# A change to a kernel

A Trainium2 kernel in raw Bass. Each change is traced through the code before it is run; then its result is given, and at the end why.

## The inputs

From the reference program:

~~~python
kernel_name = 'mk_audio_tower_d2_tok_audfeat4096_r4_3700bc'
~~~

The reference program's inputs, by name, type and shape:

~~~text
x: float32 [16, 64, 2048]
L0_tok_conv_in_w: float32 [128, 64, 7]
L0_tok_dw_w: float32 [128, 1, 5]
L0_tok_dw_b: float32 [128]
L0_tok_pw_w: float32 [128, 128, 1]
L0_tok_gn1_w: float32 [128]
L0_tok_gn1_b: float32 [128]
L0_tok_gn2_w: float32 [128]
L0_tok_gn2_b: float32 [128]
L0_attn_Wq: float32 [4096, 1024]
L0_attn_Wk: float32 [1024, 1024]
L0_attn_Wv: float32 [1024, 1024]
L0_attn_Wo: float32 [1024, 4096]
L0_ffn_route_w: float32 [8, 1024]
L0_ffn_A: float32 [8, 16, 1024]
L0_ffn_Bw: float32 [8, 1024, 16]
L1_ffn_W: float32 [1024, 1024]
L1_ffn_b: float32 [1024]
L1_ffn_Wq: float32 [256, 1024]
L1_ffn_Wk: float32 [256, 1024]
L1_ffn_A: float32 [8, 16, 1024]
L1_ffn_Bm: float32 [8, 1024, 16]
~~~

## The kernel

This version passes the check below. Parts that the changes do not touch are left out, as marked.

~~~python
from contextlib import ExitStack
import concourse.bass as bass
from concourse import mybir
F32 = mybir.dt.float32
F32R = mybir.dt.float32r
I32 = mybir.dt.int32
ALU = mybir.AluOpType
ACT = mybir.ActivationFunctionType
AX = mybir.AxisListType
P = 128
NB = 16
C_IN = 64
# ... lines 13 to 25 left out
        self.engine, self.sem, self.base, self.n = engine, sem, base, 0
# ... lines 27 to 40 left out
def landing(nc, ctx, name, shape):
    with nc.sbuf_tensor(f"{name}_raw", shape, F32) as raw:
        pass
    return raw, ctx.enter_context(nc.sbuf_tensor(name, shape, F32R))
# ... lines 45 to 76 left out
class WeightStage:
    def __init__(self, nc, ctx, w_qkv):
        self.w_qkv = w_qkv
        self.buffers = [ctx.enter_context(nc.sbuf_tensor(f"at_wstage{i}", [P, L], F32)) for i in range(2)]
        self.landed = [ctx.enter_context(nc.semaphore(f"at_w_staged{i}")) for i in range(2)]
    def load(self, sp, g, j):
        src = self.w_qkv[bass.ds(g, 1), TILE_AT[j], :, :].rearrange("a p n -> (a p) n")
        sp.dma_start(self.buffers[j % 2][:, :], src).then_inc(self.landed[j % 2], 16)
class QuarterRows:
    LINKS = 3 * QB + 1 + RSQRT_LINKS + 1
    UNITS = 2 * QB
    def __init__(self, nc, ctx, h, ident):
        def sb(n, shape, dt=F32):
            return ctx.enter_context(nc.sbuf_tensor(f"qr_{n}", shape, dt))
        def sem(n):
            return ctx.enter_context(nc.semaphore(f"qr_{n}"))
# ... lines 93 to 147 left out
def conv_stage(nc, h, ident, ones_mean, x, conv_w, dw_w, chan, pw_wT, rows, w_stage):
# ... lines 149 to 154 left out
    with ExitStack() as ctx:
        def sb(name, shape, dt=F32):
            return ctx.enter_context(nc.sbuf_tensor(name, shape, dt))
        def sem(name):
            return ctx.enter_context(nc.semaphore(name))
# ... lines 160 to 178 left out
        sp = ctx.enter_context(nc.psum_tensor("cv_sp", [P, BANK], F32))
# ... lines 180 to 208 left out
        with nc.Block() as block:
# ... lines 210 to 305 left out
            def _(dve):
# ... lines 307 to 310 left out
                def head(n, i, chunks):
                    link = Links(dve, head_done[n], i * HEAD_LINKS)
                    for c, src in enumerate(chunks):
# ... lines 314 to 318 left out
                    link(dve.bn_aggr(mv[:, n, :], st[n][:, 0:len(chunks), :]))
# ... lines 320 to 441 left out
def attention_stage(nc, h, ident, w_o, rope, rows, w_stage, next_rstd, next_shift):
    ROPED = TILES - 1
    with ExitStack() as ctx:
        def sb(name, shape, dt=F32):
            return ctx.enter_context(nc.sbuf_tensor(name, shape, dt))
        def sem(name):
            return ctx.enter_context(nc.semaphore(name))
        def psum(name):
            return ctx.enter_context(nc.psum_tensor(name, [P, BANK], F32))
# ... lines 451 to 528 left out
        with nc.Block() as block:
# ... lines 530 to 557 left out
            def _(act):
                def split_w(s, j):
                    act.wait_ge(w_stage.landed[j % 2], (s * (TILES // 2) + j // 2 + 1) * 16)
# ... lines 561 to 902 left out
class Rows:
    LINKS = 3 + RSQRT_LINKS + 1
    def __init__(self, nc, ctx, name, h, ident, split=True):
        def sb(n, shape, dt=F32):
            return ctx.enter_context(nc.sbuf_tensor(f"{name}_{n}", shape, dt))
        def sem(n):
            return ctx.enter_context(nc.semaphore(f"{name}_{n}"))
# ... lines 910 to 1013 left out
class Weight:
    CHUNK = 1024
    def __init__(self, nc, ctx, name, src):
        self.name, self.src, self.n = name, src, src.shape[1]
        self.chunks = -(-self.n // self.CHUNK)
        self.raw, self.lo = landing(nc, ctx, f"{name}_lo", [P, self.n])
        self.landed = [ctx.enter_context(nc.semaphore(f"{name}_landed{c}")) for c in range(self.chunks)]
# ... lines 1021 to 1027 left out
    def load(self, sp):
        for c in range(self.chunks):
            sp.dma_start(self.raw[:, self.cols(c)], self.src[:, self.cols(c)]).then_inc(self.landed[c], 16)
    def load_again(self, sp, landed):
        for c in range(self.chunks):
            sp.dma_start(self.raw[:, self.cols(c)], self.src[:, self.cols(c)]).then_inc(landed, 16)
    def high(self, act, chunks=None):
        for c in range(self.chunks) if chunks is None else chunks:
            act.wait_ge(self.landed[c], 16)
            act.copy(self.hi[:, self.cols(c)], self.raw[:, self.cols(c)]).then_inc(self.hi_done, 1)
    def low(self, e, chunks=None):
        for c in range(self.chunks) if chunks is None else chunks:
            e.wait_ge(self.hi_done, c + 1)
            cols = self.cols(c)
            e.tensor_tensor(self.lo[:, cols], self.raw[:, cols], self.hi[:, cols].bitcast(F32), ALU.subtract)\
             .then_inc(self.lo_done, 1)
    def ready(self, pe):
        pe.wait_ge(self.lo_done, self.chunks)
EXPERTS = 8
RANK = 16
ER = EXPERTS * RANK
ROUTED = ER + EXPERTS
TOP_K = 6
HALF = L // 2
FREQS = HALF // 2
LAGS = HALF // 2
FT = FREQS // P
class ScreenTables:
    def __init__(self, nc, ctx, f_dram, c_dram, staging):
        self.f_hi = ctx.enter_context(nc.sbuf_tensor("sc_fhi", [P, KT // 2, 2, FREQS], F32R))
        self.c_hi = ctx.enter_context(nc.sbuf_tensor("sc_chi", [P, FT, LAGS], F32R))
        self.landed = ctx.enter_context(nc.semaphore("sc_tables_landed"))
        self.rounded = ctx.enter_context(nc.semaphore("sc_tables_rounded"))
        self.f_dram, self.c_dram = f_dram, c_dram
        self.f_raw, self.c_raw = staging[:, 0:KT // 2 * L], staging[:, KT // 2 * L:KT // 2 * L + FT * HALF]
    LOADS = KT // 2 + 1
    ROUNDS = KT // 2 + 2
    def load(self, sp):
        for k in range(KT // 2):
            cols = slice(k * L, (k + 1) * L)
            sp.dma_start(self.f_raw[:, cols], self.f_dram[:, cols]).then_inc(self.landed, 16)
        sp.dma_start(self.c_raw, self.c_dram[:, FT * HALF:2 * FT * HALF]).then_inc(self.landed, 16)
    def round(self, pool):
        pool.wait_ge(self.landed, 16 * self.LOADS)
        for k in range(KT // 2):
            odd = self.f_raw[:, k * L:(k + 1) * L].rearrange("p (a j s) -> p a j s", a=2, s=2)[:, :, :, 1]
            pool.tensor_copy(self.f_hi[:, k, :, :], odd).then_inc(self.rounded, 1)
        lags = self.c_raw.rearrange("p (k n) -> p k n", n=HALF)
        pool.tensor_copy(self.c_hi[:, :, 0:LAGS - 1], lags[:, :, 0:LAGS - 1]).then_inc(self.rounded, 1)
        pool.tensor_copy(self.c_hi[:, :, LAGS - 1:LAGS], lags[:, :, HALF - 1:HALF]).then_inc(self.rounded, 1)
class RowTables:
    def __init__(self, nc, ctx):
        def table(n):
            return ctx.enter_context(nc.sbuf_tensor(f"rt_{n}", [P, NB], F32))
        self.rstd, self.shift, self.gain = table("rstd"), table("shift"), table("gain")
        self.scale, self.bias = table("scale"), table("bias")
class TileStats:
    AFTER = 1 + RSQRT_LINKS + 1
    def __init__(self, nc, ctx, name, h):
        def sb(n, shape):
            return ctx.enter_context(nc.sbuf_tensor(f"{name}_{n}", shape, F32))
        self.h = h
        self.st, self.mv = sb("st", [P, NB, 2, 6]), sb("mv", [P, NB, 2])
        self.var, self.tmp, self.dummy = sb("var", [P, NB]), sb("tmp", [P, NB]), sb("dummy", [P, 1])
        self.taken = ctx.enter_context(nc.semaphore(f"{name}_taken"))
        self.aggregated = ctx.enter_context(nc.semaphore(f"{name}_aggregated"))
        self.chain = ctx.enter_context(nc.semaphore(f"{name}_chain"))
    def take(self, dve, t, link=None):
        for c in range(2):
            last = dve.bn_stats(self.st[:, t, c, :], self.h[:, t, c * BANK:(c + 1) * BANK])
        if link:
            link(last)
        else:
            last.then_inc(self.taken, 1)
    def aggregate(self, dve, t):
        dve.wait_ge(self.taken, t + 1)
        if t:
            dve.wait_ge(self.aggregated, t)
        dve.memset(self.dummy[:, :], 0.0)
        dve.bn_aggr(self.mv[:, t, :], self.st[:, t, :, :]).then_inc(self.aggregated, 1)
    def normalizer(self, dve, link, variance, rstd, shift):
        link(dve.tensor_scalar(self.var[:, :], variance, EPS, None, ALU.add))
# ... lines 1110 to 1116 stand in the diff
    with ExitStack() as ctx:
        def sb(name, shape, dt=F32):
            return ctx.enter_context(nc.sbuf_tensor(name, shape, dt))
        def sem(name):
            return ctx.enter_context(nc.semaphore(name))
        f_hi, c_hi = tables.f_hi, tables.c_hi
        x_hi = [sb(f"sc_xhi{i}", [P, KT // 2, QT], F32R) for i in range(2)]
        power = sb("sc_power", [P, FT, QT], F32R)
        rows = RowsAhead(nc, ctx, "mx", h, ident, rstd, shift)
        b = sb("mx_b", [P, L])
        ar = sb("mx_ar", [P, KT * ROUTED])
        squares = sb("sc_squares", [P, 2, BANK])
        folded = [sb(f"sc_folded{i}", [P, HALF]) for i in range(2)]
        wh = sb("mx_wh", [P, ER])
        wt_sb = [sb(f"mx_wt{i}", [P, P]) for i in range(2)]
        logits = sb("mx_logits", [P, EXPERTS])
        best = sb("mx_best", [P, 8])
        at = sb("mx_at", [P, 8], mybir.dt.uint32)
        atf = sb("mx_atf", [P, 1])
        weight = sb("mx_weight", [P, EXPERTS])
        numbers = sb("mx_numbers", [P, EXPERTS])
        stats = TileStats(nc, ctx, "ts", h)
        most, least, zero_lag, lead = (sb(f"sc_{n}", [P, NB]) for n in ("most", "least", "zero", "lead"))
        bound = sb("sc_bound", [P, 2])
        bound_row = sb("sc_bound_row", [1, 2])
        pjb = ctx.enter_context(nc.psum_tensor("mx_pj", [P, BANK], F32))
        pj = pjb[:, 0:ROUTED]
        out = ctx.enter_context(nc.psum_tensor("mx_out", [P, 2, BANK], F32))
        fp = ctx.enter_context(nc.psum_tensor("sc_fp", [P, BANK], F32))
        wt = fp[:, 0:P]
        ri = ctx.enter_context(nc.psum_tensor("sc_ri", [P, 2, BANK], F32))
        ar_in, b_in, numbers_in = sem("mx_ar_in"), sem("mx_b_in"), sem("mx_numbers_in")
        pj_done, route = sem("mx_pj_done"), sem("mx_route")
        wh_done, wt_mm, wt_done = sem("mx_wh_done"), sem("mx_wt_mm"), sem("mx_wt_done")
        out_mm, added = sem("mx_out_mm"), sem("mx_added")
        fold_done, turned, hi_done = sem("sc_fold_done"), sem("sc_turned"), sem("sc_hi_done")
        spectrum, squared, powered = sem("sc_spectrum"), sem("sc_squared"), sem("sc_powered")
        corr_mm, topped, leads, bound_mm = sem("sc_corr_mm"), sem("sc_topped"), sem("sc_leads"), sem("sc_bound_mm")
        prime(nc, rows.sems + [pj_done, route, wh_done, wt_mm, wt_done, out_mm, added])
        ROUTE_LINKS = 5
        LAST = NB - 1
        def units_of(t):
            q, i = divmod(t, QB)
            return [(q - 1, i - 2)] if i >= 2 and q >= 1 else []
        HIGH_AT = {4: (qka, 0), 5: (qka, 1), 6: (qka, 2), 7: (qka, 3), 8: (qka, 4), 9: (bm, 0)}
        with nc.Block() as block:
            @block.sync
            def _(sp):
                sp.dma_start(ar[:, :], a_route).then_inc(ar_in, 16)
                sp.dma_start(numbers[:, :], experts).then_inc(numbers_in, 16)
                sp.dma_start(b[:, :], bw).then_inc(b_in, 16)
                tables.load(sp)
                qka.load(sp)
                bm.load(sp)
                sp.wait_ge(tables.rounded, tables.ROUNDS)
                w.load(sp)
            @block.gpsimd
            def _(pool):
                def powers(q, u):
                    pool.wait_ge(squared, q * FT + u + 1)
                    if q and u == 0:
                        pool.wait_ge(corr_mm, q)
                    pool.tensor_tensor(power[:, u, :], squares[:, 0, :], squares[:, 1, :], ALU.add).then_inc(powered, 1)
                tables.round(pool)
                for t in range(NB):
                    if t in HIGH_AT:
                        which, c = HIGH_AT[t]
                        which.low(pool, (c,))
                    for q, u in units_of(t):
                        powers(q, u)
                powers(QUARTERS - 1, 0)
                powers(QUARTERS - 1, 1)
            @block.scalar
            def _(act):
                def high(t):
                    act.wait_ge(turned, t + 1)
                    if t >= 2 * QB and t % QB == 0:
                        act.wait_ge(spectrum, (t // QB - 1) * FT)
                    act.copy(x_hi[t // QB % 2][:, :, t % QB * P:(t % QB + 1) * P],
                             fp[:, :].rearrange("p (k t) -> p k t", t=P)).then_inc(hi_done, 1)
# ... lines 1197 to 1226 left out
            def _(dve):
# ... lines 1228 to 1306 left out
                link(dve.tensor_scalar(flag[:, :], bound_row[:, 0:1], NO_WEIGHT, bound_row[:, 1:2], ALU.is_ge, ALU.mult))
# ... lines 1308 to 1392 left out
def delay_average(nc, held, ctx, h, ident, f_dram, g_dram, lags, rstd, shift):
    def sb(name, shape, dt=F32):
        return ctx.enter_context(nc.sbuf_tensor(name, shape, dt))
    fwd, inv = sb("da_fwd", [P, KT, L]), sb("da_inv", [P, KT, L])
# ... lines 1397 to 1406 left out
    tables = held.enter_context(nc.semaphore("da_tables"))
# ... lines 1408 to 1410 left out
    S = len(TURNS)
# ... lines 1412 to 1427 left out
            turn(act, t, "powerT", lambda: act.copy(xT[:, 0:5, :], tp[:, 0:5, :]))
            turn(act, t, "corr", lambda: act.copy(corr[:, :], mm[:, :, :].rearrange("p a n -> p (a n)")))
            turn(act, t, "exp", lambda: act.activation(
                weights[:, 0:TOP_K], best[:, 0:TOP_K], ACT.Exp, bias=minus[:, :], accum_out=total[:, :]))
            turn(act, t, "wT", lambda: act.copy(xT[:, :, :], tp[:, :, :]))
            turn(act, t, "w_spectrum", lambda: act.copy(ws[:, :, :], mm[:, :, :]))
            turn(act, t, "aT", lambda: act.copy(xT[:, :, :], tp[:, :, :]))
    def vector(dve):
        dve.wait_ge(tables, 48)
        dve.memset(power[:, KT // 2, :], 0.0).then_inc(cleared, 1)
        def product(out, a, b):
            return lambda: dve.tensor_tensor(out, a, b, ALU.mult)
        with dve.Fori(0, NB) as t:
            turn(dve, t, "re2", product(sq[:, 0, :], xs[:, 0, :], xs[:, 0, :]))
            turn(dve, t, "im2", product(sq[:, 1, :], xs[:, 1, :], xs[:, 1, :]))
            turn(dve, t, "power", lambda: dve.tensor_tensor(flat[:, 0:HALF], sq[:, 0, :], sq[:, 1, :], ALU.add))
            turn(dve, t, "power_0", lambda: dve.tensor_copy(flat[:, 0:1], sq[:, 0, 0:1]))
            turn(dve, t, "power_512", lambda: dve.tensor_copy(flat[:, HALF:HALF + 1], sq[:, 1, 0:1]))
            after(dve, done, t * S + TURNS.index("best"))
            dve.memset(dummy[:, :], 0.0)
            dve.max(best[:, :], corr[:, :]).then_inc(done, 1)
            after(dve, done, t * S + TURNS.index("at"))
            dve.memset(dummy[:, :], 0.0)
            dve.max_index(at[:, :], best[:, :], corr[:, :]).then_inc(done, 1)
            turn(dve, t, "at_f", lambda: dve.tensor_copy(at_f[:, :], at[:, :]))
            turn(dve, t, "minus", lambda: dve.tensor_scalar(minus[:, :], best[:, 0:1], -1.0, None, ALU.mult))
            turn(dve, t, "rtotal", lambda: dve.reciprocal(rtotal[:, :], total[:, :]))
            turn(dve, t, "weights", lambda: dve.tensor_scalar(
                weights[:, 0:TOP_K], weights[:, 0:TOP_K], rtotal[:, :], None, ALU.mult))
            for j in range(TOP_K):
                dst = spread if j == 0 else one
                turn(dve, t, "spread_0" if j == 0 else f"one_{j}", lambda: dve.tensor_scalar(
                    dst[:, :], lag_row[:, :], at_f[:, j:j + 1], weights[:, j:j + 1], ALU.is_equal, ALU.mult))
                if j:
                    turn(dve, t, f"spread_{j}", lambda: dve.tensor_tensor(
                        spread[:, :], spread[:, :], one[:, :], ALU.add))
            turn(dve, t, "rr", product(sq[:, 0, :], xs[:, 0, :], ws[:, 0, :]))
            turn(dve, t, "ii", product(sq[:, 1, :], xs[:, 1, :], ws[:, 1, :]))
            turn(dve, t, "re", lambda: dve.tensor_tensor(am[:, 0, :], sq[:, 0, :], sq[:, 1, :], ALU.add))
            turn(dve, t, "ir", product(sq[:, 0, :], xs[:, 1, :], ws[:, 0, :]))
            turn(dve, t, "ri", product(sq[:, 1, :], xs[:, 0, :], ws[:, 1, :]))
            turn(dve, t, "im", lambda: dve.tensor_tensor(am[:, 1, :], sq[:, 0, :], sq[:, 1, :], ALU.subtract))
            turn(dve, t, "re_0", product(am[:, 0, 0:1], xs[:, 0, 0:1], ws[:, 0, 0:1]))
            turn(dve, t, "re_512", product(am[:, 1, 0:1], xs[:, 1, 0:1], ws[:, 1, 0:1]))
            turn(dve, t, "added", lambda: dve.tensor_tensor(
                row(h, t), row(h, t), mm[:, :, :].rearrange("p a n -> p (a n)"), ALU.add))
    def tensor(pe):
        pe.wait_ge(tables, 48)
        def turned(t, name, src, tiles):
            after(pe, done, t * S + TURNS.index(name))
            for k in range(tiles):
                last = pe.transpose(tp[:, k, :], src[:, k * P:(k + 1) * P], ident[:, :])
            last.then_inc(done, 1)
        def transform(t, name, table, tiles):
            after(pe, done, t * S + TURNS.index(name))
            for c in range(2):
                for k in range(tiles):
                    last = pe.matmul(mm[:, c, :], xT[:, k, :], table[:, k, c * BANK:(c + 1) * BANK],
                                     start=(k == 0), stop=(k == tiles - 1))
            last.then_inc(done, 1)
        with pe.Fori(0, NB) as t:
            turned(t, "x_turned", xn, KT)
            transform(t, "x_dft", fwd, KT)
            turned(t, "power_turned", flat, KT // 2 + 1)
            transform(t, "corr_mm", inv, KT // 2 + 1)
            turned(t, "w_turned", spread, KT)
            transform(t, "w_dft", fwd, KT)
            turned(t, "a_turned", am[:, :, :].rearrange("p a n -> p (a n)"), KT)
            transform(t, "agg", inv, KT)
    return sync, scalar, vector, tensor, done, NB * S
def delay_stage(nc, average, h, after_it, flag, stats, qka, bm, w):
    sync, scalar, vector, tensor, done, turns = average
    with ExitStack() as ctx:
        again = ctx.enter_context(nc.semaphore("dl_again"))
        chain = ctx.enter_context(nc.semaphore("dl_chain"))
        high = ctx.enter_context(nc.semaphore("dl_high"))
        weights = (qka, bm)
        with nc.Block() as block:
            def only_zero(e):
                return e.value_load(flag[0:1, 0:1], min_val=0, max_val=1)
            @block.sync
            def _(sp):
                with sp.If(only_zero(sp) < 1):
                    sync(sp)
                    sp.wait_ge(chain, 2 * NB + stats.AFTER + 2)
                    for weight in (qka, bm, w):
                        weight.load_again(sp, again)
                    sp.wait_ge(again, 16 * (qka.chunks + bm.chunks + w.chunks))
            @block.tensor
            def _(pe):
                with pe.If(only_zero(pe) < 1):
                    tensor(pe)
            @block.vector
            def _(dve):
                with dve.If(only_zero(dve) < 1):
                    vector(dve)
                    after(dve, done, turns)
                    to = after_it
                    link = Links(dve, chain, 0)
                    for t in range(NB):
                        stats.take(dve, t, link)
                    for t in range(NB):
                        dve.memset(stats.dummy[:, :], 0.0)
                        link(dve.bn_aggr(stats.mv[:, t, :], stats.st[:, t, :, :]))
                    stats.normalizer(dve, link, stats.mv[:, :, 1], to.scale, to.bias)
                    link(dve.memset(to.gain[:, :], 1.0))
                    link(dve.memset(to.shift[:, :], 0.0))
                    assert link.n == 2 * NB + stats.AFTER + 2
                    n = 0
                    for weight in weights:
                        for c in range(weight.chunks):
                            n += 1
                            dve.wait_ge(high, n)
                            cols = weight.cols(c)
                            dve.tensor_tensor(weight.lo[:, cols], weight.raw[:, cols],
                                              weight.hi[:, cols].bitcast(F32), ALU.subtract)
            @block.scalar
            def _(act):
                with act.If(only_zero(act) < 1):
                    scalar(act)
                    act.wait_ge(again, 16 * (qka.chunks + bm.chunks + w.chunks))
                    for weight in weights:
                        for c in range(weight.chunks):
                            cols = weight.cols(c)
                            act.copy(weight.hi[:, cols], weight.raw[:, cols]).then_inc(high, 1)
DK = 32
QK = EXPERTS * DK
QKA = 2 * QK + ER
class RowsScaled(Rows):
    def __init__(self, nc, ctx, name, h, ident, tables):
        super().__init__(nc, ctx, name, h, ident)
        self.tables = tables
        self.grown = ctx.enter_context(nc.semaphore(f"{name}_grown"))
        self.sems.append(self.grown)
    def normalize(self, act, group, i):
        t = group * GROUP + i
        after(act, self.turned, t)
        act.activation(self.xn[:, :], row(self.h, t), ACT.Identity, bias=self.tables.bias[:, bass.ds(t, 1)],
                       scale=self.tables.scale[:, bass.ds(t, 1)]).then_inc(self.normed, 1)
    def grow(self, act, group, i):
        t = group * GROUP + i
        act.activation(row(self.h, t), row(self.h, t), ACT.Identity, bias=self.tables.shift[:, bass.ds(t, 1)],
                       scale=self.tables.gain[:, bass.ds(t, 1)]).then_inc(self.grown, 1)
def final_stage(nc, h, ident, w, qka, bm, bias, tables, out_dram):
    SC = float(DK) ** -0.5
    with ExitStack() as ctx:
        def sb(name, shape, dt=F32):
            return ctx.enter_context(nc.sbuf_tensor(name, shape, dt))
        def sem(name):
            return ctx.enter_context(nc.semaphore(name))
        w.add_high(nc, ctx)
        rows = RowsScaled(nc, ctx, "fn", h, ident, tables)
        bias_row = sb("fn_bias", [P, L])
        q = sb("fn_q", [P, QK])
        qk = sb("fn_qk", [P, QK])
        s8, w8 = sb("fn_s8", [P, EXPERTS]), sb("fn_w8", [P, EXPERTS])
        col = {n: sb(f"fn_{n}", [P, 1]) for n in ("top", "ntop", "total", "rtotal")}
        wh = sb("fn_wh", [P, ER])
        wt_hi, wt_lo = sb("fn_wthi", [P, P], F32R), sb("fn_wtlo", [P, P], F32R)
        ka = ctx.enter_context(nc.psum_tensor("fn_ka", [P, BANK], F32))
        qp = ctx.enter_context(nc.psum_tensor("fn_qp", [P, BANK], F32))
        out = ctx.enter_context(nc.psum_tensor("fn_out", [P, 2, 2, BANK], F32))
        bias_in, ka_done, q_done, gate = sem("fn_bias_in"), sem("fn_ka_done"), sem("fn_q_done"), sem("fn_gate")
        exp_done, biased = sem("fn_exp_done"), sem("fn_biased")
        wh_done, wt_mm, wthi_done, wtlo_done = sem("fn_wh_done"), sem("fn_wt_mm"), sem("fn_wthi"), sem("fn_wtlo")
        out_mm, added = sem("fn_out_mm"), sem("fn_added")
# ... lines 1594 to 1728 left out
def middle_stages(nc, h, ident, rstd, shift, mixture, delay, final, out):
    dft_fwd, dft_inv, lag_cos, lags = delay
    w_t, qka_t, bm_t, bias = final
    with ExitStack() as ctx:
        after_it = RowTables(nc, ctx)
        flag = ctx.enter_context(nc.sbuf_tensor("dl_flag", [1, 1], I32))
        ctx.enter_context(nc.sbuf_tensor("dl_line", [P, LINE], F32))
# ... lines 1736 to 1809 left out
~~~

## The check

Each version is built for the chip and then run in the instruction-level simulator with its race detector on. The run must end, and the outputs must be finite and agree with the reference within bounds. A version can fail by a data race, a semaphore race, a deadlock, NaN or inf, wrong values, a read of memory that it has not written, or a refusal by the build. The simulator fills memory that was never written with NaN and refuses most reads of bytes that still belong to an earlier tile. The race detector takes semaphore waits and drains, with what follows from them, as order. Queue order serves between TensorE's matmuls and transposes, except in the row-tile case below; on another engine it does not order a compute instruction's write after an earlier compute instruction's read, whatever the distance. It also counts as data races, when nothing orders them, two engines on one PSUM bank and 32-partition quadrant, reads included; two matmuls from different row tiles of one tiling mode into one bank and quadrant; and two Pool instructions in which different Q7 cores both read or both write the same 16 partitions, the cores being counted from each operand's start partition. A wait on an engine's compute instruction covers its earlier compute instructions. Most reads of SBUF or PSUM bytes last written under another tensor's name are refused, padding included.

## Change 1, to the kernel above

~~~diff
--- before.py
+++ after.py
@@ -1110,7 +1110,7 @@
         rsqrt(dve, rstd[:, :], self.var[:, :], self.tmp[:, :], link)
         link(dve.scalar_tensor_tensor(out=shift[:, :], in0=self.mv[:, :, 0], scalar=-1.0, in1=rstd[:, :],
                                       op0=ALU.mult, op1=ALU.mult))
-NO_WEIGHT = 150.0
+NO_WEIGHT = 3000.0
 MOST = 4096.0
 LINE = 40
 def mixture_stage(nc, h, ident, a_route, bw, experts, tables, rstd, shift, after_it, flag, qka, bm, w):
~~~

### Trace

1. The single hunk changes `NO_WEIGHT` from 150.0 to 3000.0. Its printed use is the `tensor_scalar` that writes `flag` (SBUF, [1, 1], I32) from `bound_row`. `flag` steers the four `If` blocks of `delay_stage`, with semaphores `tables`, `done`, `chain`, `again` and `high`. No shape, bank or index changes.

2. The write is `dve.tensor_scalar(flag[:, :], bound_row[:, 0:1], NO_WEIGHT, bound_row[:, 1:2], ALU.is_ge, ALU.mult)`, so flag = (bound_row[0] ≥ NO_WEIGHT) × bound_row[1]. The Trainium skill, "DVE: scalar operands, raw-bit mode, write accounting and state across instructions", gives an immediate as fp32. 3000.0 is exact in fp32, so the operand is legal. The result is still 0 or bound_row[1], which stays inside `min_val=0, max_val=1`.

3. The read is `e.value_load(flag[0:1, 0:1], ...)`, and each engine branches on `only_zero(e) < 1`. Flag 1 skips the stage; flag 0 runs the full delay average. A higher threshold can only turn a 1 into a 0. The fast path is therefore never taken more often than before, and the shortcut cannot cause wrong values.

4. Which way does the flag fall? The lines that compute `bound_row` (1228 to 1306) are left out, as are the input draws. The names give a scale. `only_zero` means all softmax weight lies on lag 0, so bound_row[0] bounds the gap between the zero-lag correlation and the other lags. Rows are normalised, and L = 1024 (two `BANK` chunks per row, `HALF` = 512). An unscaled autocorrelation at lag 0 is then about Σx² ≈ 1024, so the gap stays well under 3000. The value 150 suits a gap where exp(−gap) vanishes in fp32. The likely outcome is flag 0 and the slow path, which the passing run probably skipped. If the gap reaches 3000, the run is unchanged.

5. Do the slow-path counts match? In `delay_stage`, `take` links once per tile (16), `bn_aggr` 16 times, `normalizer` `AFTER` times, and the memsets 2 times. The assert `link.n == 2 * NB + stats.AFTER + 2` matches `sp.wait_ge(chain, 2 * NB + stats.AFTER + 2)`. `dve.wait_ge(tables, 48)` and `pe.wait_ge(tables, 48)` ask for three DMAs; `sync` is left out. `turn` and `after` order the steps one at a time on `done`, at `t * S + TURNS.index(name)`: t = 0 gives 0 to S−1, and t = 15 ends at 16·S = `turns`, which `after(dve, done, turns)` awaits.

6. Is the weight reload ordered? SP waits on `chain`, which follows `done` = `turns`, so the overwriting of `raw` comes after every turn. All reloads share `again`. The Trainium skill, "DMA: Bandwidth & Descriptors", warns that partial counts on a shared semaphore mean nothing. Both SP and ACT wait for the full `16 * (qka.chunks + bm.chunks + w.chunks)`, which only all DMAs together reach.

7. Hi/lo split: ACT writes `hi` chunk n and increments `high`. DVE waits `high` ≥ n, then writes `lo`. `landing` frees `raw` before it allocates `lo`, so the two share bytes. For n = 1 to 6 (five `qka` chunks, one `bm` chunk), the ACT read of `raw` chunk n completes before the DVE overwrite of that chunk, and later chunks use other columns. Each `raw` read follows a DMA written under the `raw` name. The last subtracts carry no increment and rely on the end of the block; that barrier is not printed.

8. Same-engine neighbours in the loop: `dve.memset(dummy...)` comes before `max` and `max_index`, each behind `after(dve, done, ...)`. The `max` increment covers the earlier memset, and the next memset waits for that count, so the `dummy` writes are ordered. The `stats.dummy` memsets follow a linked instruction. `stats.st`, `mv` and `var` belong to the `stats` passed to `delay_stage`, which is created in lines left out. Each is rewritten under its own name (`take`, `bn_aggr`, `normalizer`) before it is read. Whether they overlap `to.scale` or `h` depends on lines left out.

9. Unwritten reads: the `power[:, KT // 2, :]` memset fills the tail that `power_turned` reads over 5 tiles, and `cleared` is awaited in lines left out. `weights[:, 0:TOP_K]` is written by the Exp before use. With `minus` = −best[0], the exponents are ≤ 0 and `total` ≥ 1, so the reciprocal is finite. For a lag-0-dominant row the weights come to (1, 0, …), and the DFT round trip returns xn, consistent with `gain` 1 and `shift` 0.

10. The printed lines show no certain fault. The change either leaves the run unchanged or selects the exact path, whose printed waits and counts close. The riskiest new access is the reload of `raw` over the `da_` bytes and its later overwrite by `lo`, closed by `sp.wait_ge(chain, ...)` and `dve.wait_ge(high, n)`. The residual risks are an unseen race or stale read in the branch, then precision. The forecast is a pass.

Verdict before the run: it passes the check (chance of passing: 80 in 100).

### Result

The version failed with a data race.

~~~text
RaceCondition: Single-core race (core 0)
WRITE(da_fwd) without proper synchronization with prior op WRITE(fn_w_lo_raw) that updates fn_w_landed0 to 16, but this WRITE only waited on fn_w_landed0 >= 0. Both are SDMA packets (numbered per (queue, engine) ring, over the whole run, in the order their producers registered them): prior is packets on HWDGE queue of SP (qSPDynamicHW) engines 0,1,2,3,4,5,6,7,8,9,10,11,12,13,14,15 (#374 on engine 0); current is packets on HWDGE queue of SP (qSPDynamicHW) engines 0,1,2,3,4,5,6,7,8,9,10,11,12,13,14,15 (#382 on engine 0): same ring (engine 0), but no packet from #374 up to (not including) #382 ca [cut]
Prior Instruction I-11298 :  SP DMACopy wait:S[sc_tables_rounded]>=6 out=[dt.float32@fn_w_lo_raw_set:[[8192, 128], [1, 1024]]] in=[dt.float32@in_w_t_dram_set:[[8192, 128], [1, 1024]]] queue=qSPDynamicHW mode=Copy oob_is_err=True cce_op=AluOpType.bypass single_packet=False ant_dge_precooked=True  update:S[fn_w_landed0]+=16
Current Instruction I-12799 :  SP DMACopy out=[dt.float32@da_fwd_set:[[8192, 128], [1, 8192]]] in=[dt.float32@in_dft_fwd_dram_set:[[8192, 128], [1, 8192]]] queue=qSPDynamicHW mode=Copy oob_is_err=True cce_op=AluOpType.bypass single_packet=False ant_dge_precooked=True  update:S[da_tables]+=16
~~~

## Trying a fix

The message sets SP's DMA into `da_fwd` (I-12799) against SP's earlier DMA into `fn_w_lo_raw` (I-11298), which raises `fn_w_landed0` to 16; the later write waited only for 0. Its ring comparison is cut. In `mixture_stage`, `w.load(sp)` follows `tables.rounded` and no printed wait on `w.landed` comes after it. With `NO_WEIGHT` at 3000.0 the flag falls to 0, so `sync(sp)` runs and loads `da_fwd` over the same bytes. One queue does not order two DMA writes. The row of 8192 columns makes 8 chunks of 1024, each with its own semaphore, so this repair waits for every `landed` at 16. The wait belongs in the branch, which alone reuses the bytes. DVE and PE first wait for `tables`; ACT's opening is left out, so it gets the same waits.

~~~diff
--- before.py
+++ after.py
@@ -1509,4 +1509,6 @@
             def _(sp):
                 with sp.If(only_zero(sp) < 1):
+                    for landed in w.landed:
+                        sp.wait_ge(landed, 16)
                     sync(sp)
                     sp.wait_ge(chain, 2 * NB + stats.AFTER + 2)
@@ -1545,4 +1547,6 @@
             def _(act):
                 with act.If(only_zero(act) < 1):
+                    for landed in w.landed:
+                        act.wait_ge(landed, 16)
                     scalar(act)
                     act.wait_ge(again, 16 * (qka.chunks + bm.chunks + w.chunks))
~~~

All eight `w` loads have landed before SP issues the first delay table, and DVE and PE follow through `tables`. The loads were issued in the previous block and raise each semaphore to 16 once, so the waits can be met and no count changes; `load_again` uses `again`. The threshold stays 3000.0. The remaining risk is a second fault in the newly taken branch, such as another overlap or a precision miss in left-out lines. Chance of passing: 77 in 100.

The patched version passed the check.

The run confirms the SP waits and the ACT waits together; the patched version was not run on a chip. It cures the fault and keeps the threshold at 3000.0. The ACT hunk rests on a guess at left-out lines. "which alone reuses the bytes" is false: `landing` also lays `w.lo` over `raw`. The waits could also follow `w.load(sp)` in `mixture_stage`; that placement was not run.

## Why change 1 failed

The rule comes from the Trainium skill, "DMA: Bandwidth & Descriptors": a shared queue or ring does not order one DMA write after another, and only the full completion count of 16 shows that the data landed. Before the change, the skipped branch protected these lines. On a chip nothing guarantees the order either: a late weight write could corrupt the DFT table, though whether the timing ever allows it is not run.

The trace in hindsight. Step 4 correctly predicted the slow path. Step 6 then asked "Is the weight reload ordered?" and tested only the reload, against `chain` and `again`. No step tested the branch's first writes against the original weight loads. Step 5 passed over that place with "`sync` is left out", although step 10 named "the reload of `raw` over the `da_` bytes", so the overlay was known.

The printed code gave the warning: `w.load(sp)` is SP's last act in `mixture_stage`, `HIGH_AT` and `weights = (qka, bm)` omit `w`, and the branch had no wait before `sync(sp)`. Step 10's claim of an exact path "whose printed waits and counts close" was therefore false for the waits: `sp.wait_ge(chain, ...)` orders only the reload, not the first loads.

Step 10 also named the wrong access as the riskiest: the race lay in the first table DMA over the bytes of `w`'s loads, not in the reload. The counts in steps 5 to 7 hold.

To carry over. When a change makes a path run that writes bytes shared with other buffers, list every earlier DMA into those bytes. For each, find a wait for its full completion count ahead of the path's first write, either on the engine that issues the write or on one that this engine has since waited for. A shared queue does not supply that order.
